# Filler instructions after semaphore waits on the Pool queue and in the first token-sum step (`chunk_sum`) on the Vector queue, with a small scratch tile for them

A Trainium2 kernel in raw Bass, reviewed for correctness before it was run.

## The reference

~~~python
import numpy as np
import jax
import jax.numpy as jnp
def _softmax(x, axis=-1):
    return jax.nn.softmax(x, axis=axis)
def _gelu(x):
    return jax.nn.gelu(x, approximate=True)
def _silu(x):
    return jax.nn.silu(x)
def _sigmoid(x):
    return jax.nn.sigmoid(x)
def _layernorm(x, axis=-1, eps=1e-05):
    m = jnp.mean(x, axis=axis, keepdims=True)
    v = jnp.var(x, axis=axis, keepdims=True)
    return (x - m) / jnp.sqrt(v + eps)
def _scatter_add(tgt, idx, src, axis=0):
    return tgt.at[idx].add(src)
def _segment_sum(src, seg, n):
    return jax.ops.segment_sum(src, seg, n)
kernel_name = 'mk_metaformer_d2_conv_nchw512_r4_33ca97'
def setup_inputs(seed: int=0):
    np.random.seed(seed)
    _w = jnp.asarray
    def _rec_inputs():
        import jax
        import jax.numpy as jnp
        _gk = jax.random.key(seed)
        x = 7.22e-05 + 1 * jax.random.normal(jax.random.fold_in(_gk, 1), (16, 128, 32, 32), jnp.float32)
        return x
    x = _rec_inputs()
    def _L0_conv_setup():
        import jax, jax.numpy as jnp
        import numpy as np
        H = W = 32
        C = 128
        RED = 16
        def make_gus(v=1.5):
            idx = np.arange(H, dtype=np.float64)
            d2 = (idx[:, None] - idx[None, :]) ** 2
            g1 = np.exp(-d2 / (2.0 * v * v))
            g = np.einsum('ix,ky->ikxy', g1, g1) / (2.0 * np.pi * v * v)
            g = g / g.sum(axis=(2, 3), keepdims=True)
            return jnp.asarray(g.reshape(H * W, H, W), dtype=jnp.float32)
        def _patches3(img, h, w):
            ps = [img[:, :, dy:dy + h, dx:dx + w] for dy in range(3) for dx in range(3)]
            return jnp.stack(ps, axis=-1)
        key = jax.random.key(seed)
        ks = jax.random.split(key, 6)
        b = 16
        return {'x': jax.random.normal(ks[0], (b, C, H, W), dtype=jnp.float32), 'se_w1': jax.random.normal(ks[1], (C // RED, C), dtype=jnp.float32) * 0.02, 'se_b1': jnp.zeros((C // RED,), dtype=jnp.float32), 'se_w2': jax.random.normal(ks[2], (C, C // RED), dtype=jnp.float32) * 0.02, 'se_b2': jnp.zeros((C,), dtype=jnp.float32), 'down_w': jax.random.normal(ks[3], (C, 2 * C), dtype=jnp.float32) * 0.02, 'gus': make_gus(1.5)}
    _L0_conv_all = _L0_conv_setup()
    _L0_conv_in = {k: v for k, v in _L0_conv_all.items() if k in ('se_w1', 'se_b1', 'se_w2', 'se_b2', 'down_w', 'gus')}
    del _L0_conv_all
    def _L0_ffn_setup():
        import jax, jax.numpy as jnp
        import numpy as np
        NUM_EXPERTS = 8
        TOP_K = 2
        key = jax.random.key(seed)
        ks = jax.random.split(key, 6)
        B, S, D, F, E = (2, 512, 128, 384, NUM_EXPERTS)
        scale = 0.02
        return {'x': jax.random.normal(ks[0], (B, S, D), dtype=jnp.float32), 'Wg': jax.random.normal(ks[1], (D, E), dtype=jnp.float32) * scale, 'W1': jax.random.normal(ks[2], (E, D, F), dtype=jnp.float32) * scale, 'W2': jax.random.normal(ks[3], (E, F, D), dtype=jnp.float32) * scale, 'W3': jax.random.normal(ks[4], (E, D, F), dtype=jnp.float32) * scale, 'b3': jax.random.normal(ks[5], (E, F), dtype=jnp.float32) * scale}
    _L0_ffn_all = _L0_ffn_setup()
    _L0_ffn_in = {k: v for k, v in _L0_ffn_all.items() if k in ('Wg', 'W1', 'W2', 'W3', 'b3')}
    del _L0_ffn_all
    def _L1_conv_setup():
        import jax, jax.numpy as jnp
        import numpy as np
        from jax import lax
        DW_HASH_CH = 1337
        DW_HASH_KH = 7919
        DW_HASH_KW = 2971
        DW_HASH_LAYER = 104729
        SIGN_HASH_A = 4099
        SIGN_HASH_B = 6151
        SIGN_HASH_C = 14887
        CHANNELS = 128
        KH, KW = (7, 7)
        CODEBOOK_SIZE = 1024
        LAYER_ID = 3
        STRIDE = (1, 1)
        PADDING = ((3, 3), (3, 3))
        def _hash_tables():
            ch = np.arange(CHANNELS).reshape(CHANNELS, 1, 1)
            kh = np.arange(KH).reshape(1, KH, 1)
            kw = np.arange(KW).reshape(1, 1, KW)
            idx = (ch * DW_HASH_CH + kh * DW_HASH_KH + kw * DW_HASH_KW + LAYER_ID * DW_HASH_LAYER) % CODEBOOK_SIZE
            bits = (ch * SIGN_HASH_A + kh * SIGN_HASH_B + kw * SIGN_HASH_C + LAYER_ID * (SIGN_HASH_A + 29)) % 2
            signs = bits.astype(np.float32) * 2.0 - 1.0
            return (jnp.asarray(idx), jnp.asarray(signs))
        _IDX, _SIGNS = _hash_tables()
        key = jax.random.key(seed)
        k1, k2 = jax.random.split(key)
        x = jax.random.normal(k1, (16, CHANNELS, 24, 24), dtype=jnp.float32)
        codebook = jax.random.normal(k2, (CODEBOOK_SIZE,), dtype=jnp.float32) * 0.01
        bias = jnp.zeros((CHANNELS,), dtype=jnp.float32)
        return {'x': x, 'codebook': codebook, 'bias': bias}
    _L1_conv_all = _L1_conv_setup()
    _L1_conv_in = {k: v for k, v in _L1_conv_all.items() if k in ('codebook', 'bias')}
    del _L1_conv_all
    def _L1_ffn_setup():
        import jax, jax.numpy as jnp
        import numpy as np
        import math
        B, T, D = (4, 2048, 128)
        E, K, F = (8, 2, 512)
        CAP_FACTOR = 1.25
        key = jax.random.key(seed)
        ks = jax.random.split(key, 4)
        return {'x': jax.random.normal(ks[0], (B, T, D), jnp.float32), 'gate_w': jax.random.normal(ks[1], (E, D), jnp.float32) * 0.01, 'w1': jax.random.normal(ks[2], (E, D, F), jnp.float32) * (1.0 / np.sqrt(D)), 'b1': jnp.zeros((E, F), jnp.float32), 'w2': jax.random.normal(ks[3], (E, F, D), jnp.float32) * (1.0 / np.sqrt(F)), 'b2': jnp.zeros((E, D), jnp.float32)}
    _L1_ffn_all = _L1_ffn_setup()
    _L1_ffn_in = {k: v for k, v in _L1_ffn_all.items() if k in ('gate_w', 'w1', 'b1', 'w2', 'b2')}
    del _L1_ffn_all
    return {'x': x, 'L0_conv_se_w1': _L0_conv_in['se_w1'], 'L0_conv_se_b1': _L0_conv_in['se_b1'], 'L0_conv_se_w2': _L0_conv_in['se_w2'], 'L0_conv_se_b2': _L0_conv_in['se_b2'], 'L0_conv_down_w': _L0_conv_in['down_w'], 'L0_conv_gus': _L0_conv_in['gus'], 'L0_ffn_Wg': _L0_ffn_in['Wg'], 'L0_ffn_W1': _L0_ffn_in['W1'], 'L0_ffn_W2': _L0_ffn_in['W2'], 'L0_ffn_W3': _L0_ffn_in['W3'], 'L0_ffn_b3': _L0_ffn_in['b3'], 'L1_conv_codebook': _L1_conv_in['codebook'], 'L1_conv_bias': _L1_conv_in['bias'], 'L1_ffn_gate_w': _L1_ffn_in['gate_w'], 'L1_ffn_w1': _L1_ffn_in['w1'], 'L1_ffn_b1': _L1_ffn_in['b1'], 'L1_ffn_w2': _L1_ffn_in['w2'], 'L1_ffn_b2': _L1_ffn_in['b2']}
def reference(x, L0_conv_se_w1, L0_conv_se_b1, L0_conv_se_w2, L0_conv_se_b2, L0_conv_down_w, L0_conv_gus, L0_ffn_Wg, L0_ffn_W1, L0_ffn_W2, L0_ffn_W3, L0_ffn_b3, L1_conv_codebook, L1_conv_bias, L1_ffn_gate_w, L1_ffn_w1, L1_ffn_b1, L1_ffn_w2, L1_ffn_b2):
    import jax
    import jax.numpy as jnp
    def _L0_conv_ref(x, se_w1, se_b1, se_w2, se_b2, down_w, gus):
        import jax, jax.numpy as jnp
        import numpy as np
        H = W = 32
        C = 128
        RED = 16
        def make_gus(v=1.5):
            idx = np.arange(H, dtype=np.float64)
            d2 = (idx[:, None] - idx[None, :]) ** 2
            g1 = np.exp(-d2 / (2.0 * v * v))
            g = np.einsum('ix,ky->ikxy', g1, g1) / (2.0 * np.pi * v * v)
            g = g / g.sum(axis=(2, 3), keepdims=True)
            return jnp.asarray(g.reshape(H * W, H, W), dtype=jnp.float32)
        def _patches3(img, h, w):
            ps = [img[:, :, dy:dy + h, dx:dx + w] for dy in range(3) for dx in range(3)]
            return jnp.stack(ps, axis=-1)
        b, c, h, w = x.shape
        s = x.mean(axis=(2, 3))
        y = jax.nn.relu(s @ se_w1.T + se_b1)
        y = jax.nn.sigmoid(y @ se_w2.T + se_b2)
        out32 = x * y[:, :, None, None]
        gus_out = jnp.einsum('pyx,bcyx->bpc', gus, out32).reshape(b, c, h, w)
        sig = jax.nn.sigmoid(out32)
        sigp = _patches3(jnp.pad(sig, ((0, 0), (0, 0), (1, 1), (1, 1))), h, w)
        ffp = _patches3(jnp.pad(out32, ((0, 0), (0, 0), (1, 1), (1, 1))), h, w)
        logits = jnp.einsum('bcyx,bcyxk->byxk', sig, sigp) / c
        attn = jax.nn.softmax(logits, axis=-1)
        g2 = jnp.einsum('byxk,bcyxk->byxc', attn, ffp)
        out_csa = g2.reshape(b, c, h, w)
        cat = jnp.concatenate([gus_out, out_csa], axis=1)
        z = jnp.einsum('oi,biyx->boyx', down_w, cat)
        mu = z.mean(axis=(2, 3), keepdims=True)
        var = z.var(axis=(2, 3), keepdims=True)
        zn = (z - mu) * jax.lax.rsqrt(var + 1e-05)
        return jnp.where(zn >= 0, zn, 0.2 * zn)
    def _L0_ffn_ref(x, Wg, W1, W2, W3, b3):
        import jax, jax.numpy as jnp
        import numpy as np
        NUM_EXPERTS = 8
        TOP_K = 2
        logits = jnp.einsum('bsd,de->bse', x, Wg)
        top_logits, top_idx = jax.lax.top_k(logits, TOP_K)
        top_w = jax.nn.softmax(top_logits, axis=-1)
        onehot = jax.nn.one_hot(top_idx, NUM_EXPERTS, dtype=x.dtype)
        C = jnp.sum(onehot * top_w[..., None], axis=-2)
        h = jnp.einsum('bsd,edf->bsef', x, W1)
        g = jnp.einsum('bsd,edf->bsef', x, W3) + b3
        act = jax.nn.silu(h) * g
        out = jnp.einsum('bse,bsef,efd->bsd', C, act, W2)
        return out
    def _L1_conv_ref(x, codebook, bias):
        import jax, jax.numpy as jnp
        import numpy as np
        from jax import lax
        DW_HASH_CH = 1337
        DW_HASH_KH = 7919
        DW_HASH_KW = 2971
        DW_HASH_LAYER = 104729
        SIGN_HASH_A = 4099
        SIGN_HASH_B = 6151
        SIGN_HASH_C = 14887
        CHANNELS = 128
        KH, KW = (7, 7)
        CODEBOOK_SIZE = 1024
        LAYER_ID = 3
        STRIDE = (1, 1)
        PADDING = ((3, 3), (3, 3))
        def _hash_tables():
            ch = np.arange(CHANNELS).reshape(CHANNELS, 1, 1)
            kh = np.arange(KH).reshape(1, KH, 1)
            kw = np.arange(KW).reshape(1, 1, KW)
            idx = (ch * DW_HASH_CH + kh * DW_HASH_KH + kw * DW_HASH_KW + LAYER_ID * DW_HASH_LAYER) % CODEBOOK_SIZE
            bits = (ch * SIGN_HASH_A + kh * SIGN_HASH_B + kw * SIGN_HASH_C + LAYER_ID * (SIGN_HASH_A + 29)) % 2
            signs = bits.astype(np.float32) * 2.0 - 1.0
            return (jnp.asarray(idx), jnp.asarray(signs))
        _IDX, _SIGNS = _hash_tables()
        weight = codebook[_IDX] * _SIGNS.astype(codebook.dtype)
        weight = weight[:, None, :, :]
        out = lax.conv_general_dilated(x, weight, window_strides=STRIDE, padding=PADDING, dimension_numbers=('NCHW', 'OIHW', 'NCHW'), feature_group_count=CHANNELS)
        return out + bias[None, :, None, None]
    def _L1_ffn_ref(x, gate_w, w1, b1, w2, b2):
        import jax, jax.numpy as jnp
        import numpy as np
        import math
        B, T, D = (4, 2048, 128)
        E, K, F = (8, 2, 512)
        CAP_FACTOR = 1.25
        Bx, Tx, Dx = x.shape
        N = Bx * Tx
        C = math.ceil(CAP_FACTOR * N / E)
        xf = x.reshape(N, Dx)
        probs = jax.nn.softmax(xf @ gate_w.T, axis=-1)
        topk_vals, topk_idx = jax.lax.top_k(probs, K)
        topk_vals = topk_vals / topk_vals.sum(-1, keepdims=True)
        flat_e = topk_idx.reshape(N * K)
        onehot = jax.nn.one_hot(flat_e, E, dtype=jnp.int32)
        pos = jnp.cumsum(onehot, axis=0)[jnp.arange(N * K), flat_e] - 1
        keep = pos < C
        pos_safe = jnp.where(keep, pos, C)
        token_ids = jnp.repeat(jnp.arange(N), K)
        buf = jnp.zeros((E, C + 1, Dx), x.dtype).at[flat_e, pos_safe].set(xf[token_ids])
        expert_in = buf[:, :C]
        h = jax.nn.gelu(jnp.einsum('ecd,edf->ecf', expert_in, w1) + b1[:, None, :], approximate=False)
        expert_out = jnp.einsum('ecf,efd->ecd', h, w2) + b2[:, None, :]
        gathered = expert_out[flat_e, jnp.minimum(pos_safe, C - 1)]
        w = (topk_vals.reshape(N * K) * keep).astype(x.dtype)
        out = (gathered * w[:, None]).reshape(N, K, Dx).sum(axis=1)
        return out.reshape(Bx, Tx, Dx)
    def _gn(v, G=32, eps=1e-05):
        B_, C_, H_, W_ = v.shape
        g = v.reshape(B_, G, C_ // G, H_, W_)
        m = jnp.mean(g, axis=(2, 3, 4), keepdims=True)
        s = jnp.var(g, axis=(2, 3, 4), keepdims=True)
        return ((g - m) / jnp.sqrt(s + eps)).reshape(v.shape)
    def _ln_c(v, eps=1e-06):
        m = jnp.mean(v, axis=1, keepdims=True)
        s = jnp.var(v, axis=1, keepdims=True)
        return (v - m) / jnp.sqrt(s + eps)
    def _ln_t(v, eps=1e-05):
        m = jnp.mean(v, axis=-1, keepdims=True)
        s = jnp.var(v, axis=-1, keepdims=True)
        return (v - m) / jnp.sqrt(s + eps)
    def _to_tokens(v):
        B_, C_, H_, W_ = v.shape
        return v.reshape(B_, C_, H_ * W_).transpose(0, 2, 1)
    def _from_tokens(t, like):
        B_, C_, H_, W_ = like.shape
        return t.transpose(0, 2, 1).reshape(B_, C_, H_, W_)
    x = x + _L0_conv_ref(_ln_c(x), L0_conv_se_w1, L0_conv_se_b1, L0_conv_se_w2, L0_conv_se_b2, L0_conv_down_w, L0_conv_gus)
    t = _to_tokens(x)
    t = t + _L0_ffn_ref(_ln_t(t), L0_ffn_Wg, L0_ffn_W1, L0_ffn_W2, L0_ffn_W3, L0_ffn_b3)
    x = _from_tokens(t, x)
    x = x + _L1_conv_ref(_ln_c(x), L1_conv_codebook, L1_conv_bias)
    t = _to_tokens(x)
    t = t + _L1_ffn_ref(_ln_t(t), L1_ffn_gate_w, L1_ffn_w1, L1_ffn_b1, L1_ffn_w2, L1_ffn_b2)
    x = _from_tokens(t, x)
    return x
_drawn_inputs = setup_inputs
def setup_inputs(seed=0):
    import zlib
    import numpy as np
    out = dict(_drawn_inputs(seed))
    spreads = {'L0_conv_se_b1': (0.0, 0.8),
     'L0_conv_se_b2': (0.0, 0.1),
     'L1_conv_bias': (0.0, 0.1),
     'L1_ffn_b1': (0.0, 0.27),
     'L1_ffn_b2': (0.0, 0.1)}
    factors = {'L0_conv_se_w1': 24.281, 'L0_conv_se_w2': 7.394, 'L0_ffn_b3': 20.64}
    for name, (base, spread) in spreads.items():
        noise = np.random.default_rng([zlib.crc32(name.encode()), seed]).standard_normal(out[name].shape)
        drawn = base * np.exp(spread * noise) if base else spread * noise
        out[name] = jnp.asarray(drawn.astype(out[name].dtype))
    for name, factor in factors.items():
        out[name] = (out[name] * factor).astype(out[name].dtype)
    return out
~~~

## The kernel before

This version passed the check below.

Parts that the change does not touch are left out, as marked.

~~~python
from contextlib import ExitStack
import concourse.bass as bass
from concourse import mybir
F32 = mybir.dt.float32
I32 = mybir.dt.int32
U32 = mybir.dt.uint32
ALU = mybir.AluOpType
ACT = mybir.ActivationFunctionType
AX_X = mybir.AxisListType.X
P = 128
class Order:
    def __init__(self, eng, sem, visit, per):
        self.eng, self.sem, self.base, self.per, self.k = eng, sem, visit * per, per, 0
    def step(self, ins):
        ins.then_inc(self.sem, 1)
        self.k += 1
    def settle(self):
        self.eng.wait_ge(self.sem, self.base + self.k)
    def link(self, ins):
        self.step(ins)
        self.settle()
    def end(self):
        assert self.k == self.per, (self.sem, self.k, self.per)
RSQRT_LINKS = 10
# ... lines 25 to 49 left out
STAT_LINKS = 7
# ... lines 51 to 59 left out
B, C, HW = 16, 128, 1024
IMG = 32
NBLK = B * HW // P
KB = HW // P
PAIRS = B // 2
E8 = 8
WIN = 6 * IMG
XS_W = 132
HALO = HW + 2 * IMG
GROUPS = 2
GB = NBLK // GROUPS
F0 = 384
FC0 = F0 // P
RING = 4
TILES0 = -(-(2 * GB + E8 - 1) // RING) * RING
F1 = 512
FC1 = F1 // P
CAP = -(-5 * B * HW // (4 * E8))
CT = CAP // P
assert CT * P == CAP
QT = 4
ROW_W = 132
NOWHERE = 1 << 20
TOKENS = B * HW
KER = 7
CODES = 1024
CG = 8
NCG = C // CG
EDGE = KER // 2
DX = 2 * IMG - 1
def code_place(kh, kw):
    inverse = pow(1337 % CODES, -1, CODES)
    return (kh * 7919 + kw * 2971 + 3 * 104729) * inverse % CODES
def metaformer(nc, x, se_w1, se_b1, se_w2, se_b2, down_w, gus, moe_wg, moe_w1, moe_w2, moe_w3, moe_b3,
               codebook, conv_bias, gate_w, ffn_w1, ffn_b1, ffn_w2, ffn_b2, out):
    hid = se_w1.shape[0]
    with ExitStack() as ctx:
        sems = {}
        def sem(name):
            if name not in sems:
                sems[name] = ctx.enter_context(nc.semaphore(name))
            return sems[name]
        WORDS = 53200
        arena = Arena(ctx.enter_context(nc.sbuf_tensor("arena", [P, WORDS], F32)), WORDS)
        tp = [ctx.enter_context(nc.psum_tensor(f"tp{i}", [P, 1024], F32)) for i in range(2)]
        zp = [ctx.enter_context(nc.psum_tensor(f"zp{i}", [P, 512], F32)) for i in range(2)]
        gp = [ctx.enter_context(nc.psum_tensor(f"gp{i}", [P, 512], F32)) for i in range(2)]
        xt = arena.take(NBLK, P)
        ident = arena.take(P)
        ones = arena.take(P)
        upper = arena.take(P)
        logits = arena.take(NBLK, E8)
        ln_mean = arena.take(NBLK)
        ln_rstd = arena.take(NBLK)
        ln_var = arena.take(16)
        rs_int = arena.take(16)
        rs_tmp = arena.take(16)
        moe_wg_s = arena.take(E8)
        gate_s = arena.take(E8)
        prefer = arena.take(E8)
        cap_base = arena.take(E8)
        carry = arena.take(E8)
        taken = arena.take(E8)
        n_tiles = arena.take(E8)
        first_slot = arena.take(E8)
        tile_no = arena.take(TILES0)
        tile_expert = [arena.take(TILES0) for _ in range(GROUPS)]
        slot = arena.take(2, NBLK)
        weight = arena.take(2, NBLK)
        row_id = arena.take(2, NBLK)
        fill = arena.take(ROW_W)
        piece = arena.take(4, ROW_W)
        piece_slot = arena.take(4)
        top = arena.take(4, GB)
        e_hot = arena.take(2, GB, E8)
        e_tmp = arena.take(3, GB, E8)
        phase = arena.at
        wg = arena.take(8, KB, P)
        w2t = arena.take(P)
        mask = arena.take(6, IMG)
        npad = arena.take(KB)
        w1t_se = arena.take(hid)
        w2t_se = arena.take(P)
        b1_se = arena.take(1)
        b2_se = arena.take(1)
        hidden = arena.take(2)
        xsum = arena.take(2)
        gatey = arena.take(2)
# ... lines 148 to 206 left out
        def scratch(name, *shape):
            return nc.dram_tensor(name, shape, F32, kind="Internal").ap()
# ... lines 209 to 222 left out
        block = ctx.enter_context(nc.Block())
        def pipeline(eng, visit, route=None, aside=None):
            visit(0, 0, True, False, False)
            if aside is not None:
                aside(0)
            visit(1, 1, True, True, False)
            if aside is not None:
                aside(1)
            with eng.Fori(1, 3) as turn:
                visit(2 * turn, 0, True, True, True)
                visit(2 * turn + 1, 1, True, True, True)
            if route is not None:
                route(0)
            visit(6, 0, True, True, True)
            visit(7, 1, True, True, True)
            visit(PAIRS, 0, False, True, True)
            visit(PAIRS + 1, 1, False, False, True)
            if route is not None:
                route(1)
        @block.sync
        def _(sp):
# ... lines 244 to 276 left out
            def fill_slots(m, first, rows):
                sp.dma_start(slots[m].rearrange("(p r) w -> p r w", p=P)[:, bass.ds(first, rows), :],
                             fill.rearrange("p (a w) -> p a w", a=1).to_broadcast([P, rows, ROW_W])
                             ).then_inc(sem(f"fill_out{m}"), 16)
            def visit(i, s, front, mid, back):
                if front and not (isinstance(i, int) and i == 0):
                    sp.wait_ge(sem("f1_done"), 2 * i)
                    sp.dma_start(xc, x[bass.ds(2 * i, 2)].rearrange("b c p -> c b p")).then_inc(sem("x_in"), 16)
                if back:
                    for b in range(2):
                        if not (isinstance(i, int) and i == 2 and b == 0):
                            sp.wait_ge(sem("x1_ready"), 2 * (i - 2) + b)
                        if b == 0 and not (isinstance(i, int) and i == 2):
                            sp.wait_ge(sem("lg_done"), 2 * (i - 2))
                        sp.dma_start(xr, x[bass.ds(2 * (i - 2) + b, 1)].rearrange("b c p -> c (b p)")
# ... lines 292 to 298 left out
                if back:
                    m = int(isinstance(i, int))
                    fill_slots(m, (i - 2 - 4 * m) * (TILES0 // 4), TILES0 // 4)
            pipeline(sp, visit, aside=aside)
            sp.wait_ge(sem("z_ready"), 8 * PAIRS)
            sp.wait_ge(sem("lg_ready"), PAIRS)
# ... lines 305 to 349 left out
            def load_results(turn, dst, used, name):
                for u in range(2):
                    if not (isinstance(turn, int) and turn == 0):
                        sp.wait_ge(sem(used), 2 * turn + u - 1)
                    sp.dma_start(dst[u].rearrange("p k s c -> p k (s c)"), by_token[:, bass.ds(4 * (2 * turn + u), 4), :]
# ... lines 355 to 359 left out
                load_toep(g)
            sp.wait_ge(sem("x3_ready"), C // 4)
            def load_expert(e, s):
                for dst, src in ((fw1[s], ffn_w1[bass.ds(e, 1)].rearrange("e d f -> d (e f)")),
                                 (fw2[s], ffn_w2[bass.ds(e, 1)].rearrange("e (c f) d -> f (e c) d", f=P)),
                                 (fb1[s], ffn_b1[bass.ds(e, 1)].rearrange("e (c f) -> f (e c)", f=P)),
                                 (fb2[s], ffn_b2[bass.ds(e, 1)].partition_broadcast(P))):
                    sp.dma_start(dst, src, allow_slow_non_contiguous=True).then_inc(sem(f"expert_in{s}"), 16)
            load_expert(0, 0)
            load_expert(1, 1)
            for q in range(4):
                sp.wait_ge(sem(f"piece_out{q}"), 16 * (GB // 2) * 4)
            per = CT // QT
            def load_quads(pair, s):
                for m in range(per):
                    sp.wait_ge(sem(f"yq_out{m}"), 64 * (2 * pair + s))
                    sp.dma_start(quad_in[m], slots[2][bass.ds((2 * per * pair + per * s + m) * QT * P, QT * P), :]
                                 .rearrange("(q p) w -> p q w", p=P)).then_inc(sem(f"quad_in{m}"), 16)
            load_quads(0, 0)
            load_quads(0, 1)
            with sp.Fori(1, E8 // 2) as pair:
                for s in range(2):
                    sp.wait_ge(sem("yq_ready"), per * (2 * pair - 1 + s))
                    load_expert(2 * pair + s, s)
                    load_quads(pair, s)
            for m in range(per):
                sp.wait_ge(sem(f"yq_out{m}"), 64 * E8)
            load_results(0, y_fin, "fin_ready", "yf_in")
            with sp.Fori(1, NBLK // 8) as turn:
                load_results(turn, y_fin, "fin_ready", "yf_in")
        @block.gpsimd
        def _(pool):
            g = nc.gpsimd
            n = [0]
            def link(ins):
                n[0] += 1
                ins.then_inc(sem("pool_own"), 1)
                pool.wait_ge(sem("pool_own"), n[0])
            g.memset(ident, 0.0)
            g.memset(ones, 1.0)
            g.memset(fill, 0.0)
            g.memset(carry, 0.0)
            link(g.memset(piece.rearrange("p a b -> p (a b)"), 0.0))
            link(g.iota(code_idx.bitcast(I32), pattern=[[P * 1337 % CODES, 8]], base=0, channel_multiplier=1337 % CODES))
            g.iota(fill[:, P:P + 1].bitcast(I32), pattern=[[0, 1]], base=NOWHERE, channel_multiplier=0)
            for k in range(2):
                g.iota(row_id[:, k, :].bitcast(I32), pattern=[[2 * P, NBLK]], base=k, channel_multiplier=2)
            exact = dict(allow_small_or_imprecise_dtypes=True)
            g.iota(prefer, pattern=[[-1, E8]], base=E8, channel_multiplier=0, **exact)
            g.iota(cap_base, pattern=[[CAP, E8]], base=0, channel_multiplier=0, **exact)
            g.iota(tile_no, pattern=[[1, TILES0]], base=0, channel_multiplier=0, **exact)
            link(g.iota(tap_sign.bitcast(I32), pattern=[[1, P]], base=0, channel_multiplier=1))
            g.memset(t32[:, 6:7], 0.0).then_inc(sem("iotas"), 1)
            g.memset(mask.rearrange("p a b -> p (a b)"), 0.0)
            g.memset(npad, 3.0)
            for s in range(2):
                g.memset(xs[s][:, :, :, P:P + 1], 1.0)
            g.memset(sig[:, :, 0:IMG], 0.0)
            link(g.memset(sig[:, :, HALO - IMG:HALO], 0.0))
            link(g.affine_select(out=ident, in_=ident, compare_op=ALU.not_equal, fill=1.0, base=0,
                                 pattern=[[-1, P]], channel_multiplier=1))
            link(g.affine_select(out=upper, in_=ones, compare_op=ALU.is_gt, fill=0.0, base=0,
                                 pattern=[[1, P]], channel_multiplier=-1))
            for y in range(4):
                band = mask[IMG * y:IMG * y + IMG, y:y + 3, :]
                one = ones[IMG * y:IMG * y + IMG, 0:96].rearrange("p (a b) -> p a b", a=3)
                link(g.affine_select(out=band, in_=one, compare_op=ALU.is_ge, fill=0.0, base=1,
                                     pattern=[[0, 3], [-1, IMG]], channel_multiplier=1))
                link(g.affine_select(out=band, in_=band, compare_op=ALU.is_ge, fill=0.0, base=1,
                                     pattern=[[0, 3], [1, IMG]], channel_multiplier=-1))
            g.memset(npad[0:IMG, 0:1], 2.0)
            link(g.memset(npad[P - IMG:P, KB - 1:KB], 2.0))
            link(g.iota(t32[:, 0:1].bitcast(I32), pattern=[[0, 1]], base=0, channel_multiplier=1))
            g.memset(t32[:, 4:5], 0.0).then_inc(sem("pool_const"), 1)
            pool.wait_ge(sem("code_idx"), 1)
            for a in range(CODES // P):
                g.indirect_dma_start(code_val[:, a:a + 1], None, codebook.rearrange("(n a) -> n a", a=1),
                                     bass.IndirectOffsetOnAxis(ap=code_idx[:, a:a + 1].bitcast(U32), axis=0),
                                     bounds_check=CODES - 1, oob_is_err=False).then_inc(sem("codes_in"), 16)
            def send(r, q, turn):
                g.indirect_dma_start(slots[min(r, 2)], bass.IndirectOffsetOnAxis(ap=piece_slot[:, q:q + 1].bitcast(U32), axis=0),
                                     piece[:, q, :], None, bounds_check=slots[min(r, 2)].shape[0] - 1, oob_is_err=False
                                     ).then_inc(sem(f"piece_out{q}"), 16)
            pool.wait_ge(sem("fill_out0"), 16 * 4)
            pool.wait_ge(sem("dist_out"), 16 * KER)
            pool.wait_ge(sem("slots_ready"), 1)
            with pool.Fori(0, GB // 2) as turn:
                for u in range(2):
                    blk = 2 * turn + u
                    for k in range(2):
                        q = 2 * u + k
                        pool.wait_ge(sem(f"piece_out{q}"), 16 * turn)
                        row = piece[:, q, 0:P]
                        if k == 0:
                            g.tensor_tensor(row, xt[:, bass.ds(blk, 1), :].rearrange("p a c -> p (a c)"),
                                            ln_mean[:, bass.ds(blk, 1)].to_broadcast([P, P]), ALU.subtract
                                            ).then_inc(sem(f"centred{q}"), 1)
                            pool.wait_ge(sem(f"centred{q}"), turn + 1)
                            g.tensor_tensor(row, row, ln_rstd[:, bass.ds(blk, 1)].to_broadcast([P, P]), ALU.mult
                                            ).then_inc(sem(f"row_own{q}"), 1)
                            pool.wait_ge(sem(f"row_own{q}"), turn + 1)
                        else:
                            g.tensor_copy(row, piece[:, q - 1, 0:P])
                        g.tensor_copy(piece[:, q, P:P + 1].bitcast(I32), row_id[:, k, bass.ds(blk, 1)].bitcast(I32))
                        g.tensor_copy(piece_slot[:, q:q + 1].bitcast(I32), slot[:, k, bass.ds(blk, 1)].bitcast(I32)
                                      ).then_inc(sem(f"piece_made{q}"), 1)
                        pool.wait_ge(sem(f"piece_made{q}"), turn + 1)
                        send(0, q, turn)
            def result_out(visit, q):
                pool.wait_ge(sem("y_ready"), RING * visit + q + 1)
                g.indirect_dma_start(results, bass.IndirectOffsetOnAxis(ap=tile_in[q][:, P:P + 1].bitcast(U32), axis=0),
                                     y_tile[q], None, bounds_check=2 * TOKENS - 1, oob_is_err=False
                                     ).then_inc(sem(f"y_out{q}"), 16)
            def piece_out(r, turn, q):
                pool.wait_ge(sem(f"piece_made{q}"), r * (GB // 2) + turn + 1)
                send(r, q, turn)
            turns = TILES0 // RING
            pool.wait_ge(sem("fill_out1"), 16 * 4)
            pool.wait_ge(sem("slots_ready"), 2)
            for s in range(2):
                g.memset(toep[s].rearrange("p a b c -> p (a b c)"), 0.0).then_inc(sem("toep_zero"), 1)
            with pool.Fori(0, GB // 2) as turn:
                for q in range(RING):
                    piece_out(1, turn, q)
                    result_out(turn, q)
            for visit in list(range(GB // 2, turns)):
                for q in range(RING):
                    result_out(visit, q)
            with pool.Fori(turns, 2 * turns) as visit:
                for q in range(RING):
                    result_out(visit, q)
            pool.wait_ge(sem("convb_in"), 16)
            with pool.Fori(0, NBLK // 4) as n:
                pool.wait_ge(sem("xn3_ready"), n + 1)
                part = xt[:, bass.ds(4 * n, 4), :]
                g.tensor_tensor(part, part, conv_b.rearrange("p (a c) -> p a c", a=1).to_broadcast([P, 4, P]), ALU.add
                                ).then_inc(sem("biased"), 1)
            pool.wait_ge(sem("fill_out2"), 16 * (E8 * CT // 5))
            for r in (2, 3):
                with pool.Fori(0, GB // 2) as turn:
                    for q in range(4):
                        piece_out(r, turn, q)
            per = CT // QT
            with pool.Fori(0, E8 // 2) as pair:
                for n in range(2 * per):
                    m, u = n % per, n % 2
                    pool.wait_ge(sem("yq_ready"), 2 * per * pair + n + 1)
                    for q in range(QT):
                        g.indirect_dma_start(results, bass.IndirectOffsetOnAxis(ap=quad_in[m][:, q, P:P + 1].bitcast(U32), axis=0),
                                             y_quad[u][:, q, :], None, bounds_check=2 * TOKENS - 1, oob_is_err=False
                                             ).then_inc(sem(f"yq_out{m}"), 16)
        @block.tensor
        def _(pe):
            t = nc.tensor
            pe.wait_ge(sem("pool_const"), 1)
            pe.wait_ge(sem("const_in"), 16 * 7)
            t.transpose(gp[0][:, 0:P], dw_s[:, 0:P], ident)
            t.transpose(gp[0][:, P:2 * P], dw_s[:, P:2 * P], ident).then_inc(sem("wt_done"), 1)
            pe.wait_ge(sem("w1t_ready"), 1)
            pe.wait_ge(sem("gus_in"), 16)
            for j in range(8):
                dst = tp[j % 2]
                if j >= 2:
                    pe.wait_ge(sem("wg_ready"), j - 1)
                for k in range(KB):
                    m = t.matmul(dst[:, P * k:P * k + P], gus_s[:, j, P * k:P * k + P], w1t, start=True, stop=True)
                m.then_inc(sem("wg_done"), 1)
            pe.wait_ge(sem("wg_ready"), 8)
            def visit(i, s, front, mid, back):
                c = 1 - s
                def product(j):
                    if not mid:
                        return
                    if not (isinstance(i, int) and i == 1 and j < 2):
                        pe.wait_ge(sem("z_ready"), 8 * (i - 1) + j - 1)
                    dst = zp[j % 2][:, 0:2 * P].rearrange("p (b c) -> p b c", b=2)
                    for k in range(KB):
                        t.matmul(dst, wg[:, j, k, :], xs[c][:, :, k, 0:P], start=(k == 0), stop=False)
                    if j == 0:
                        pe.wait_ge(sem("g2r_in"), 256 * i)
                    t.matmul(dst, w2t, g2r[c][:, :, j, :], start=False, stop=True).then_inc(sem("z_done"), 1)
                product(0)
                product(1)
                if isinstance(i, int) and i == 6:
                    ranks(0)
                if front:
                    pe.wait_ge(sem("x_in"), 16 * (i + 1))
                    if not (isinstance(i, int) and i == 0):
                        pe.wait_ge(sem("exp_ready"), 8 * i)
                    for b in range(2):
# ... lines 550 to 552 left out
                if back:
                    for b in range(2):
                        pe.wait_ge(sem("x1_ready"), 2 * (i - 2) + b + 1)
                        if front:
                            pe.wait_ge(sem("xs_out"), 2 * i + b + 1)
                        elif isinstance(i, int):
                            pe.wait_ge(sem("exp_ready"), 8 * PAIRS)
                            if i > PAIRS:
# ... lines 561 to 580 left out
                if front:
                    pe.wait_ge(sem("xnc_ready"), 2 * i + 2)
                    if not (isinstance(i, int) and i == 0):
                        pe.wait_ge(sem("g2_ready"), 8 * i)
                    if isinstance(i, int) and i == 6:
                        pe.wait_ge(sem("ranks_read"), 1)
                    t.matmul(gp[0][0:hid, 0:2], w1t_se, xsum, start=True, stop=True).then_inc(sem("se1_done"), 1)
# ... lines 588 to 600 left out
                if back:
                    for b in range(2):
                        pe.wait_ge(sem("tnc_ready"), 2 * (i - 2) + b + 1)
                        if b == 0 and not (isinstance(i, int) and i <= 2):
                            pe.wait_ge(sem("lg_ready"), i - 2)
                        if not front:
# ... lines 607 to 652 left out
            def ranks(r):
# ... lines 654 to 660 left out
                t.matmul(gp[0][:, :], upper, mask_r, start=True, stop=True)
                t.matmul(gp[1][:, :], ones, mask_r, start=True, stop=True).then_inc(sem("ranked"), 1)
            pipeline(pe, visit)
            ranks(1)
            turns = TILES0 // RING
            pe.wait_ge(sem("moe_in"), 64)
            pe.wait_ge(sem("ranks_read"), 2)
            def expert_tiles(g):
                te = tile_expert[g].bitcast(I32)
                def up(turn, q, first=False):
                    T = g * TILES0 + RING * turn + q
# ... lines 672 to 680 left out
                def down_2(n, u):
                    T = g * TILES0 + n
                    e = expert_of[1 - u]
                    pe.wait_ge(sem("act_t_ready"), T + 1)
                    if not (g == 0 and isinstance(n, int) and n == 0):
                        pe.wait_ge(sem("y_ready"), T)
                    for c in range(FC0):
# ... lines 688 to 691 left out
                def turn_tiles(turn, first, last):
                    for q in range(RING):
                        n, u = RING * turn + q, q % 2
                        T = g * TILES0 + n
# ... lines 696 to 810 left out
        def _(act):
            A = nc.scalar.activation
            def visit(i, s, front, mid, back):
                def z_out(j):
                    if mid:
                        act.wait_ge(sem("z_done"), 8 * (i - 1) + j + 1)
                        if j == 0 and not (isinstance(i, int) and i < 3):
                            act.wait_ge(sem("d1_done"), 2 * (i - 2))
                        A(zz[1 - s][:, :, P * j:P * j + P], zp[j % 2][:, 0:2 * P].rearrange("p (b c) -> p b c", b=2),
# ... lines 820 to 825 left out
                if front:
                    for b in range(2):
                        act.wait_ge(sem("f1_done"), 2 * i + b + 1)
                        if b == 0 and not (isinstance(i, int) and i < 2):
                            act.wait_ge(sem("z_done"), 8 * (i - 1))
                        A(xs[s][:, b, :, 0:P], tp[b][:, :].rearrange("p (k c) -> p k c", k=KB), ACT.Copy
# ... lines 832 to 843 left out
                if front:
                    for b in range(2):
                        act.wait_ge(sem("f2_done"), 2 * i + b + 1)
                        if not (isinstance(i, int) and i == 0):
                            act.wait_ge(sem("gram_done"), 8 * i)
                        A(sig[:, b, IMG:IMG + HW], tp[b][:, :], ACT.Copy, accum_out=xsum[:, b:b + 1]
# ... lines 850 to 855 left out
                if back:
                    for b in range(2):
                        act.wait_ge(sem("d3_done"), 2 * (i - 2) + b + 1)
                        if b:
                            act.wait_ge(sem("lg_done"), 2 * (i - 2) + b)
                        elif not (isinstance(i, int) and i <= 2):
                            act.wait_ge(sem("lg_done"), 2 * (i - 2))
                        A(tnc, tp[b][:, :].rearrange("p (k c) -> p k c", k=KB), ACT.Copy).then_inc(sem("tnc_ready"), 1)
# ... lines 864 to 867 left out
                if front:
# ... lines 869 to 875 left out
                    for b in range(2):
                        for kk in range(4):
                            act.wait_ge(sem("gram_done"), 4 * (2 * i + b) + kk + 1)
                            if kk == 0 and b:
                                act.wait_ge(sem("at_done"), 8 * i + 4)
                            elif kk == 0 and not (isinstance(i, int) and i == 0):
                                act.wait_ge(sem("at_done"), 8 * i)
                            src = tp[kk // 2][:, 512 * (kk % 2):512 * (kk % 2) + 512].rearrange("p (a w) -> p a w", a=2)
# ... lines 884 to 889 left out
            def weights(r):
# ... lines 891 to 893 left out
                A(weight[:, 1, part], top[:, 2, :], ACT.Sigmoid, scale=-1.0).then_inc(sem("weighed"), 1)
            pipeline(act, visit, weights)
            turns = TILES0 // RING
            def hidden_out(T, u):
# ... lines 898 to 966 left out
        def _(dve):
# ... lines 968 to 987 left out
            for j in range(8):
                dve.wait_ge(sem("wg_done"), j + 1)
                v.tensor_copy(wg[:, j].rearrange("p k c -> p (k c)"), tp[j % 2][:, :]).then_inc(sem("wg_ready"), 1)
            def visit(i, s, front, mid, back):
                if back:
                    o = Order(dve, sem("dve_zstat"), i - 2, 16)
# ... lines 994 to 1003 left out
                    dve.wait_ge(sem("zvar"), i - 1)
                    if not (isinstance(i, int) and i == 2):
                        dve.wait_ge(sem("zn_ready"), 2 * (i - 2))
                    last = rsqrt(v, o, ln_var[:, 0:2], rs_int[:, 0:2].bitcast(I32), rs_tmp[:, 0:2],
# ... lines 1008 to 1034 left out
                if back:
# ... lines 1036 to 1042 left out
                    for b in range(2):
# ... lines 1044 to 1055 left out
                        if b:
                            dve.wait_ge(sem("d3_done"), 2 * (i - 2) + b)
                        elif not (isinstance(i, int) and i == 2):
                            dve.wait_ge(sem("d3_done"), 2 * (i - 2))
                        for k in range(KB):
# ... lines 1061 to 1069 left out
                if front:
# ... lines 1071 to 1076 left out
                    for b in range(2):
# ... lines 1078 to 1082 left out
                        if b:
                            dve.wait_ge(sem("g2r_in"), 128 * (2 * i + b))
                        elif not (isinstance(i, int) and i == 0):
                            dve.wait_ge(sem("g2r_in"), 256 * i)
                        o = Order(dve, sem("dve_g2"), 2 * i + b, 8)
                        if b or not (isinstance(i, int) and i == 0):
                            dve.wait_ge(sem("g2_ready"), 4 * (2 * i + b))
                        for kk in range(4):
# ... lines 1091 to 1109 left out
            def route(r):
# ... lines 1111 to 1134 left out
                for e in range(E8):
                    last = v.tensor_tensor_scan(sums[:, e, :], ones[:, 0:GB], count[:, :, e], 0.0, ALU.mult, ALU.add)
                o.link(last)
                o.link(v.tensor_tensor(place, sums.rearrange("p e k -> p k e"), count, ALU.subtract))
# ... lines 1139 to 1141 left out
                if r < 2:
# ... lines 1143 to 1145 left out
                    o.link(v.tensor_copy(n_tiles, ti))
                    o.link(v.tensor_tensor_scan(taken, ones[:, 0:E8], n_tiles, 0.0, ALU.mult, ALU.add))
                    o.link(v.tensor_tensor(first_slot, taken, n_tiles, ALU.subtract))
                    o.link(v.tensor_scalar(first_slot, first_slot, float(P), None, ALU.mult))
# ... lines 1150 to 1185 left out
            def make_pieces(r, turn, u):
                blk = GB * (r % 2) + 2 * turn + u
                for k in range(2):
# ... lines 1189 to 1193 left out
                    v.tensor_copy(piece_slot[:, q:q + 1].bitcast(I32), slot[:, k, bass.ds(blk, 1)].bitcast(I32)
                                  ).then_inc(sem(f"piece_made{q}"), 1)
            pipeline(dve, visit, route, aside)
            turns = TILES0 // RING
            def y_out_of(g, turn, q):
                T = g * TILES0 + RING * turn + q
# ... lines 1200 to 1202 left out
            def turn_tiles(g, turn, first, last, pieces):
                te = tile_expert[g].bitcast(I32)
                for q in range(RING):
                    n, u = RING * turn + q, q % 2
                    T = g * TILES0 + n
                    e = dve.value_load(te[0:1, bass.ds(n, 1)], min_val=0, max_val=E8 - 1)
                    dve.wait_ge(sem("g_done"), T + 1)
                    if not (g == 0 and first and q < 2):
                        dve.wait_ge(sem("act_ready"), T - 1)
                    v.tensor_tensor(act_g[u], tp[1][:, 512 * u:512 * u + F0], b3_s[:, bass.ds(e * F0, F0)], ALU.add
                                    ).then_inc(sem("g_biased"), 1)
                    dve.wait_ge(sem("g_biased"), T + 1)
                    dve.wait_ge(sem("silu_ready"), T + 1)
                    v.tensor_tensor(act_h[u], act_h[u], act_g[u], ALU.mult).then_inc(sem("act_ready"), 1)
                    if not (first and q == 0):
                        y_out_of(g, turn if q else turn - 1, (q - 1) % RING)
                    if pieces and q % 2:
                        make_pieces(1, turn, q // 2)
                if last:
                    y_out_of(g, turn, q)
            turn_tiles(0, 0, True, False, True)
            with dve.Fori(1, GB // 2) as turn:
                turn_tiles(0, turn, False, False, True)
            for turn in range(GB // 2, turns):
                turn_tiles(0, turn, False, turn == turns - 1, False)
            turn_tiles(1, 0, True, False, False)
            with dve.Fori(1, turns - 1) as turn:
                turn_tiles(1, turn, False, False, False)
            turn_tiles(1, turns - 1, False, True, False)
            KC = KB // 2
            flat = lambda z: z.rearrange("p a c -> p (a c)")
            def chunk_sum(turn, u):
                n = 2 * turn + u
                o = Order(dve, sem("dve_sum"), n, 3 + STAT_LINKS + RSQRT_LINKS)
                dve.wait_ge(sem(f"y_in{u}"), 16 * (turn + 1))
                for k in range(KC):
                    at = xt[:, bass.ds(KC * n + k, 1), :]
                    last = v.scalar_tensor_tensor(out=flat(at), in0=y_in[u][:, k, 0, :], scalar=weight[:, 0, bass.ds(KC * n + k, 1)],
                                                  in1=flat(at), op0=ALU.mult, op1=ALU.add)
                o.link(last)
                for k in range(KC):
                    at = xt[:, bass.ds(KC * n + k, 1), :]
                    last = v.scalar_tensor_tensor(out=flat(at), in0=y_in[u][:, k, 1, :], scalar=weight[:, 1, bass.ds(KC * n + k, 1)],
                                                  in1=flat(at), op0=ALU.mult, op1=ALU.add)
                last.then_inc(sem("x2_ready"), 1)
                dve.wait_ge(sem("x2_ready"), n + 1)
                for k in range(KC):
                    last = v.bn_stats(st_c[:, k, :], xt[:, bass.ds(KC * n + k, 1), :])
                o.link(last)
                if not (isinstance(turn, int) and turn == 0):
                    dve.wait_ge(sem("xn3_ready"), n - 1)
                token_stats(v, o, st_c, mean_c[u], var_c[:, 0:KC], rst_c[:, 0:KC], 1e-6, KC)
                last = rsqrt(v, o, var_c[:, 0:KC], rsi_c[:, 0:KC].bitcast(I32), rst_c[:, 0:KC],
                             lambda t, y: v.scalar_tensor_tensor(out=rstd_c[u], in0=t, scalar=1.5, in1=y,
                                                                 op0=ALU.add, op1=ALU.mult))
                o.link(last)
                v.scalar_tensor_tensor(out=mean_c[u], in0=mean_c[u], scalar=-1.0, in1=rstd_c[u], op0=ALU.mult, op1=ALU.mult
                                       ).then_inc(sem("stats3"), 1)
                o.end()
            dve.wait_ge(sem("weighed"), 2)
            for u in range(2):
                chunk_sum(0, u)
            with dve.Fori(1, NBLK // 8) as turn:
                for u in range(2):
                    chunk_sum(turn, u)
            dve.wait_ge(sem("biased"), NBLK // 4)
            with dve.Fori(0, NCG // 4) as turn:
                for n in range(8):
                    at = xt[:, :, bass.ds(32 * turn + 4 * n, 4)]
                    dve.wait_ge(sem("conv_done"), 8 * turn + n + 1)
                    v.tensor_tensor(at, at, banks[n].rearrange("p (c k) -> p k c", c=4), ALU.add).then_inc(sem("x3_ready"), 1)
            dve.wait_ge(sem("x3_ready"), C // 4)
            def take_logits(n, u):
                dve.wait_ge(sem("lg4_done"), n + 1)
                v.tensor_copy(logits[:, bass.ds(KB * n, KB), :], zp[u][:, 0:KB * E8].rearrange("p (k e) -> p k e", e=E8)
                              ).then_inc(sem("lg4_ready"), 1)
            def router(turn, u):
                n = 2 * turn + u
                o = Order(dve, sem("dve_router"), n, 1 + STAT_LINKS + RSQRT_LINKS)
                for k in range(KB):
                    last = v.bn_stats(st_r[:, k, :], xt[:, bass.ds(KB * n + k, 1), :])
                o.link(last)
                token_stats(v, o, st_r, ln_mean[:, bass.ds(KB * n, KB)], var_r, rst_r, 1e-5, KB)
                last = rsqrt(v, o, var_r, rsi_r.bitcast(I32), rst_r,
                             lambda t, y: v.scalar_tensor_tensor(out=ln_rstd[:, bass.ds(KB * n, KB)], in0=t,
                                                                 scalar=1.5, in1=y, op0=ALU.add, op1=ALU.mult))
                last.then_inc(sem("rstd_r"), 1)
                dve.wait_ge(sem("rstd_r"), n + 1)
                if not (isinstance(turn, int) and turn == 0):
                    dve.wait_ge(sem("tn4_done"), n - 1)
                for k in range(KB):
# ... lines 1294 to 1296 left out
                last.then_inc(sem("tn4_ready"), 1)
                if not (isinstance(turn, int) and turn == 0 and u == 0):
                    take_logits(n - 1, 1 - u)
                o.end()
# ... lines 1301 to 1320 left out
            def final_sum(turn, u):
                n = 2 * turn + u
                o = Order(dve, sem("dve_final"), n, 1)
                dve.wait_ge(sem(f"yf_in{u}"), 16 * (turn + 1))
                if not (isinstance(turn, int) and turn == 0):
                    dve.wait_ge(sem("fin_t_done"), n - 1)
                for k in range(KC):
# ... lines 1328 to 1342 left out
_INS = ['x', 'L0_conv_se_w1', 'L0_conv_se_b1', 'L0_conv_se_w2', 'L0_conv_se_b2', 'L0_conv_down_w', 'L0_conv_gus',
        'L0_ffn_Wg', 'L0_ffn_W1', 'L0_ffn_W2', 'L0_ffn_W3', 'L0_ffn_b3', 'L1_conv_codebook', 'L1_conv_bias',
        'L1_ffn_gate_w', 'L1_ffn_w1', 'L1_ffn_b1', 'L1_ffn_w2', 'L1_ffn_b2']
def kernel(**inputs):
# ... lines 1347 to 1353 left out
    for name in _INS:
# ... lines 1355 to 1357 left out
        args.append(nc.dram_tensor(f"in_{name}", a.shape, _mybir.dt.from_np(a.dtype), kind="ExternalInput").ap())
    args.append(nc.dram_tensor("out", (B, C, HW), F32, kind="ExternalOutput").ap())
# ... lines 1360 to 1363 left out
~~~

## The change

The change puts a short dummy instruction between a wait and the work that depends on it. On Pool a `[P, 1]` multiply follows the loop-valued waits that guard row building, scatters, result writes and the bias add. On Vector a `[P, 1]` memset separates the in-place token sums from the `bn_stats` that read them. Both write to a new two-column tile `idle`, one column per engine, and no result depends on its contents.

~~~diff
--- before.py
+++ after.py
@@ -104,8 +104,9 @@
         tp = [ctx.enter_context(nc.psum_tensor(f"tp{i}", [P, 1024], F32)) for i in range(2)]
         zp = [ctx.enter_context(nc.psum_tensor(f"zp{i}", [P, 512], F32)) for i in range(2)]
         gp = [ctx.enter_context(nc.psum_tensor(f"gp{i}", [P, 512], F32)) for i in range(2)]
         xt = arena.take(NBLK, P)
+        idle = arena.take(2)
         ident = arena.take(P)
         ones = arena.take(P)
         upper = arena.take(P)
         logits = arena.take(NBLK, E8)
@@ -395,8 +396,9 @@
                 n[0] += 1
                 ins.then_inc(sem("pool_own"), 1)
                 pool.wait_ge(sem("pool_own"), n[0])
             g.memset(ident, 0.0)
+            g.memset(idle, 0.0)
             g.memset(ones, 1.0)
             g.memset(fill, 0.0)
             g.memset(carry, 0.0)
             link(g.memset(piece.rearrange("p a b -> p (a b)"), 0.0))
@@ -435,8 +437,10 @@
             for a in range(CODES // P):
                 g.indirect_dma_start(code_val[:, a:a + 1], None, codebook.rearrange("(n a) -> n a", a=1),
                                      bass.IndirectOffsetOnAxis(ap=code_idx[:, a:a + 1].bitcast(U32), axis=0),
                                      bounds_check=CODES - 1, oob_is_err=False).then_inc(sem("codes_in"), 16)
+            def hold():
+                g.tensor_tensor(idle[:, 1:2], ones[:, 0:1], ones[:, 0:1], ALU.mult)
             def send(r, q, turn):
                 g.indirect_dma_start(slots[min(r, 2)], bass.IndirectOffsetOnAxis(ap=piece_slot[:, q:q + 1].bitcast(U32), axis=0),
                                      piece[:, q, :], None, bounds_check=slots[min(r, 2)].shape[0] - 1, oob_is_err=False
                                      ).then_inc(sem(f"piece_out{q}"), 16)
@@ -448,8 +452,9 @@
                     blk = 2 * turn + u
                     for k in range(2):
                         q = 2 * u + k
                         pool.wait_ge(sem(f"piece_out{q}"), 16 * turn)
+                        hold()
                         row = piece[:, q, 0:P]
                         if k == 0:
                             g.tensor_tensor(row, xt[:, bass.ds(blk, 1), :].rearrange("p a c -> p (a c)"),
                                             ln_mean[:, bass.ds(blk, 1)].to_broadcast([P, P]), ALU.subtract
@@ -463,16 +468,20 @@
                         g.tensor_copy(piece[:, q, P:P + 1].bitcast(I32), row_id[:, k, bass.ds(blk, 1)].bitcast(I32))
                         g.tensor_copy(piece_slot[:, q:q + 1].bitcast(I32), slot[:, k, bass.ds(blk, 1)].bitcast(I32)
                                       ).then_inc(sem(f"piece_made{q}"), 1)
                         pool.wait_ge(sem(f"piece_made{q}"), turn + 1)
+                        hold()
                         send(0, q, turn)
             def result_out(visit, q):
                 pool.wait_ge(sem("y_ready"), RING * visit + q + 1)
+                if not isinstance(visit, int):
+                    hold()
                 g.indirect_dma_start(results, bass.IndirectOffsetOnAxis(ap=tile_in[q][:, P:P + 1].bitcast(U32), axis=0),
                                      y_tile[q], None, bounds_check=2 * TOKENS - 1, oob_is_err=False
                                      ).then_inc(sem(f"y_out{q}"), 16)
             def piece_out(r, turn, q):
                 pool.wait_ge(sem(f"piece_made{q}"), r * (GB // 2) + turn + 1)
+                hold()
                 send(r, q, turn)
             turns = TILES0 // RING
             pool.wait_ge(sem("fill_out1"), 16 * 4)
             pool.wait_ge(sem("slots_ready"), 2)
@@ -490,8 +499,9 @@
                     result_out(visit, q)
             pool.wait_ge(sem("convb_in"), 16)
             with pool.Fori(0, NBLK // 4) as n:
                 pool.wait_ge(sem("xn3_ready"), n + 1)
+                hold()
                 part = xt[:, bass.ds(4 * n, 4), :]
                 g.tensor_tensor(part, part, conv_b.rearrange("p (a c) -> p a c", a=1).to_broadcast([P, 4, P]), ALU.add
                                 ).then_inc(sem("biased"), 1)
             pool.wait_ge(sem("fill_out2"), 16 * (E8 * CT // 5))
@@ -503,8 +513,9 @@
             with pool.Fori(0, E8 // 2) as pair:
                 for n in range(2 * per):
                     m, u = n % per, n % 2
                     pool.wait_ge(sem("yq_ready"), 2 * per * pair + n + 1)
+                    hold()
                     for q in range(QT):
                         g.indirect_dma_start(results, bass.IndirectOffsetOnAxis(ap=quad_in[m][:, q, P:P + 1].bitcast(U32), axis=0),
                                              y_quad[u][:, q, :], None, bounds_check=2 * TOKENS - 1, oob_is_err=False
                                              ).then_inc(sem(f"yq_out{m}"), 16)
@@ -1245,8 +1256,9 @@
                     last = v.scalar_tensor_tensor(out=flat(at), in0=y_in[u][:, k, 1, :], scalar=weight[:, 1, bass.ds(KC * n + k, 1)],
                                                   in1=flat(at), op0=ALU.mult, op1=ALU.add)
                 last.then_inc(sem("x2_ready"), 1)
                 dve.wait_ge(sem("x2_ready"), n + 1)
+                v.memset(idle[:, 0:1], 0.0)
                 for k in range(KC):
                     last = v.bn_stats(st_c[:, k, :], xt[:, bass.ds(KC * n + k, 1), :])
                 o.link(last)
                 if not (isinstance(turn, int) and turn == 0):
~~~

## The check

The check is the build for the chip, then a run in the instruction-level simulator with its race detector on. The run must end, and the outputs must be finite and agree with the reference within bounds. The ways it can end:

A. it passes
B. a data race: two accesses to the same memory (SBUF, PSUM or DRAM) that nothing orders, a PSUM bank conflict among them
C. a semaphore race: a wait that different increments can meet, or an increment or clear that is not ordered with a wait and can change what the wait sees
D. deadlock or hang: instructions wait on each other for ever, whether the build finds the cycle, the simulator stops, or the run times out
E. NaN or inf turns up in an output or on the way
F. wrong values: finite, but they differ from the reference by more than the check allows
G. a read of memory that was never written or still holds another tile's data, or an access out of bounds
H. the build refuses the kernel: no space, an operand or instruction that the hardware rules do not allow, or a check of the builder such as low-precision accumulation
I. the chip stops the program with an error

## The review, before the run

**Pool against Pool on `idle[:, 1:2]` (least trusted).** `hold()` writes this column and carries no `then_inc`. In the first distribution loop each q runs two holds. The first is closed by the wait on `piece_made{q}`, whose increment sits on a later Pool instruction. The second is followed only by `send(0, q, turn)` and then `pool.wait_ge(sem(f"piece_out{q}"), 16 * turn)` for the next q. On trip 0 that threshold is zero, so no semaphore separates the second hold of q=0 from the first hold of q=1.

The same holds for `piece_out`, `result_out` and the `yq_ready` loop. There the waits are on Vector, and within each loop none proves that the loop's previous hold has finished.

This is write-after-write on one engine, over the same column and the same partitions. Each Q7 core therefore rewrites only its own 16 partitions. The Trainium skill ("GPSIMD Engine Reference") warns of a Pool instruction that reads partitions a different core wrote, and nothing reads this column. The kernel that passed already has unsynchronised same-engine overwrites on PE, where the `k` loop of `product` rewrites one `dst` with no wait. That is weaker evidence for Pool. A detector that demands a wait for every same-engine overwrite would report these pairs.

**Vector against Vector on `idle[:, 0:1]`.** The memset in `chunk_sum` is followed by `bn_stats` and `o.link(last)`, which waits on a later instruction of the same queue. The next chunk's memset comes after that, so consecutive writes are ordered.

**Pool against Vector.** The initial `g.memset(idle, 0.0)` covers both columns and precedes `link(g.memset(piece...))`, so Pool has waited past it. Vector touches its column only in `chunk_sum`, after `dve.wait_ge(sem(f"y_in{u}"), ...)`. Those loads read `results`, which Pool scattered much later. After that the engines use disjoint columns.

**Inputs of the filler.** `hold()` reads `ones[:, 0:1]` twice. `ones` is set and linked at the start, lies in the permanent part of the arena, and is only read afterwards. No uninitialised read arises. The products are 1.0 and the memset writes 0.0, so no NaN appears.

**Semaphore counts.** Neither filler increments anything.
- `pool_own` still counts only the `link` calls.
- `x2_ready` remains one per chunk, matching `n + 1`.
- The `Order` in `chunk_sum` still takes `3 + STAT_LINKS + RSQRT_LINKS` steps, because the memset is not linked, so `o.end()` still holds.
- `piece_out`, `piece_made`, `y_out`, `yq_out` and `biased` keep their increments on the same instructions.

No new wait exists, so no new cycle can form.

**Work ordering.** The fillers come after the waits, and the DMA or compute behind them keeps its guard. For example, `biased` still follows `xn3_ready >= n + 1`. The static visits 32 and 33 skip the filler in `result_out`, which changes nothing there.

**Space and layout.** The permanent takes through `e_tmp` summed to 22,816 words per partition and become 22,818, if `take` adds no padding. Later tiles move by 8 bytes, which keeps fp32 alignment. The arena remains 53,200 words. Some phase lists are not shown, so a phase that already filled the arena exactly would overflow. Two words make that unlikely.

**Operand rules.** `g.tensor_tensor` takes SBUF operands of one dtype and shape `[P, 1]`, with the same argument order as the existing Pool calls. The Vector memset is an ordinary SBUF write. PSUM is untouched, so bank use is unchanged.

**Numerics.** No arithmetic on `xt`, `piece` or the statistics changes. The Trainium skill ("VectorE: DVE Perf Modes") says that a semaphore or one intervening op removes the stale same-engine read. The code now has both before `bn_stats`.

The remaining question is whether unsignalled rewrites of a dead Pool column count as a race. In-order, same-partition writes with no reader are more likely to be accepted than reported.

Chances: A 62%, B 27%, C 1%, D 2%, E 0.5%, F 2%, G 1%, H 4%, I 0.5%.

Forecast: A

## The result

The version failed with a data race.

~~~text
RaceCondition: Single-core race (core 0)
WRITE(arena) without proper synchronization with prior op WRITE(arena) which is Pool instruction #54, but this WRITE is only synchronized with Pool instructions through #53.
Prior Instruction I-1134 :  PL TensorTensor wait:S[piece_made0]>=R[Pool_tmp_1108] out=[dt.float32@arena_set+16385:[[53200, 128], [1, 1]]] in=[dt.float32@arena_set+16514:[[53200, 128], [1, 1]], dt.float32@arena_set+16514:[[53200, 128], [1, 1]]] op=AluOpType.mult 
Current Instruction I-1139 :  PL TensorTensor wait:S[piece_out1]>=R[Pool_tmp_1089] out=[dt.float32@arena_set+16385:[[53200, 128], [1, 1]]] in=[dt.float32@arena_set+16514:[[53200, 128], [1, 1]], dt.float32@arena_set+16514:[[53200, 128], [1, 1]]] op=AluOpType.mult 
~~~

## The repair

A later version passed the same check. Against the failing version:

~~~diff
--- before.py
+++ after.py
@@ -433,19 +433,19 @@
             link(g.memset(npad[P - IMG:P, KB - 1:KB], 2.0))
             link(g.iota(t32[:, 0:1].bitcast(I32), pattern=[[0, 1]], base=0, channel_multiplier=1))
             g.memset(t32[:, 4:5], 0.0).then_inc(sem("pool_const"), 1)
             pool.wait_ge(sem("code_idx"), 1)
             for a in range(CODES // P):
                 g.indirect_dma_start(code_val[:, a:a + 1], None, codebook.rearrange("(n a) -> n a", a=1),
                                      bass.IndirectOffsetOnAxis(ap=code_idx[:, a:a + 1].bitcast(U32), axis=0),
                                      bounds_check=CODES - 1, oob_is_err=False).then_inc(sem("codes_in"), 16)
             def hold():
-                g.tensor_tensor(idle[:, 1:2], ones[:, 0:1], ones[:, 0:1], ALU.mult)
+                pool.wait_ge(sem("pool_const"), 1)
             def send(r, q, turn):
                 g.indirect_dma_start(slots[min(r, 2)], bass.IndirectOffsetOnAxis(ap=piece_slot[:, q:q + 1].bitcast(U32), axis=0),
                                      piece[:, q, :], None, bounds_check=slots[min(r, 2)].shape[0] - 1, oob_is_err=False
                                      ).then_inc(sem(f"piece_out{q}"), 16)
             pool.wait_ge(sem("fill_out0"), 16 * 4)
             pool.wait_ge(sem("dist_out"), 16 * KER)
             pool.wait_ge(sem("slots_ready"), 1)
             with pool.Fori(0, GB // 2) as turn:
                 for u in range(2):
~~~

## Why

**The fault.** `hold()` writes one fixed column and signals nobody:

`g.tensor_tensor(idle[:, 1:2], ones[:, 0:1], ones[:, 0:1], ALU.mult)`

It has no `then_inc`. A later write of `idle[:, 1:2]` is therefore ordered behind it, in this code, only if Pool first passes a wait that depends, directly or through another engine, on an increment carried by a later Pool instruction. Several call sites put no such wait between two calls.

**The pair in the message.** Both instructions write `arena_set+16385`. `xt` takes `NBLK * P` = 128 × 128 = 16384 words, so `idle` occupies words 16384 and 16385, and 16385 is `idle[:, 1:2]`. The input at 16514 is `ones`: `ident` fills 16386 to 16513 in between.

The prior write carries `wait:S[piece_made0]`, so it is the second `hold()` of q=0, directly before `send(0, q, turn)`. The current write carries `wait:S[piece_out1]`, so it is the first `hold()` of q=1. In code order, with u=0:

1. `g.tensor_copy(piece_slot...)` for q=0 increments `piece_made0`.
2. Pool waits for `piece_made0`, then issues the second hold of q=0.
3. `send(0, q, turn)` issues the scatter, which increments `piece_out0`.
4. Pool waits `piece_out1 >= 16 * turn`, then issues the first hold of q=1.

The last wait that reports on Pool's own work is the one in step 2. It covers work up to the `tensor_copy` and not the hold behind it. This fits "only synchronized with Pool instructions through #53" with the hold as #54.

The wait in step 4 cannot help on any trip. On trip 0 its threshold is zero. On trip t it counts q=1 scatters of earlier trips, all issued before this trip's q=0 hold.

The two holds within one q are ordered, because the wait on `piece_made{q}` covers a `tensor_copy` that follows the first hold.

**The repair.** The single changed line makes `hold()` a wait:

`pool.wait_ge(sem("pool_const"), 1)`

It writes no memory, so the Pool overwrites of `idle[:, 1:2]` disappear at every call site. This removes the conflicting accesses and does not hide them from the checker. Among the lines shown, `pool_const` is raised once, by `g.memset(t32[:, 4:5], 0.0).then_inc(sem("pool_const"), 1)`, earlier on the same queue. The wait therefore asks only for something Pool has already issued, and it adds no cycle.

**Lines with nothing to do with the fault.** The tile `idle`, its initial `g.memset(idle, 0.0)` and the Vector `v.memset(idle[:, 0:1], 0.0)` all stay in the version that passed. The Vector memset is closed each time by `o.link(last)`, which waits on the `bn_stats` behind it.

**What the evidence does not settle.** The run stopped at the first report. The holds in `piece_out`, `result_out`, the `xn3_ready` loop and the `yq_ready` loop have the same shape, but whether each would be reported was not run. Giving the multiply its own counter and wait should also order the writes (not run). Whether a wait, or the multiply before it, spaces the queue as intended is not shown.

## On a chip

Probably only the checker objects: both instructions write 1.0 × 1.0 to the same column and nothing reads it. The Trainium skill page "GPSIMD Engine Reference" says each Q7 core serves its own 16 partitions of every instruction, and the hazard it describes is a read of partitions that another core wrote. No run on a chip is shown.

## The review in hindsight

The review found the exact pair, saying that "no semaphore separates the second hold of q=0 from the first hold of q=1", and gave B 27%. It named the cause and chose A.

The step that went wrong is the closing one: "In-order, same-partition writes with no reader are more likely to be accepted than reported". That asks whether the overwrite does harm, while the checker asks whether anything orders it. Part of the support came from the `product` loop on PE, where matmuls accumulate into one PSUM group. That says little about plain SBUF writes on Pool, and the review itself called it weaker evidence.

Pool's own code in the passing version pointed the other way. `g.memset(fill, 0.0)` is followed by a `link(...)` before `g.iota(fill[:, P:P + 1]...)` overwrites part of it. `g.memset(npad, 3.0)` likewise has several links before `g.memset(npad[0:IMG, 0:1], 2.0)`. Both are same-engine overwrites that the second instruction does not read, and both sit behind a wait on `pool_own`. No unordered SBUF overwrite on Pool is shown in the kernel that passed.

A smaller point: the argument used trip 0, which is enough for a race, and the threshold `16 * turn` leaves the pair unordered on every trip.

## What to carry to other kernels

A dummy instruction that writes memory is an access like any other. If it goes into a loop or is called from several places on an engine other than PE, check that each write of its scratch column is followed, before the next, by an explicit drain of that engine or by a wait on that engine that depends, directly or through another engine, on an increment from that instruction or a later compute instruction on the same engine. This race detector reported two writes by one engine, of the same value, to a column that nothing reads, so program order and harmlessness did not excuse these Pool writes in this check. A filler that writes nothing, such as a wait already satisfied, has no such conflict, as the version that passed shows; whether it does the filler's job is a separate question that was not tested.
